# A change to a kernel

A Trainium2 kernel in raw Bass. Each change is traced through the code before it is run; then its result is given, and at the end why.

## The inputs

From the reference program:

~~~python
kernel_name = 'mk_adj_preln_d2_adj_r2_4b2689'
~~~

The reference program's inputs, by name, type and shape:

~~~text
x: float32 [4096, 128]
adj: float32 [4096, 4096]
L0_gnn_kernel: float32 [128, 128]
L0_gnn_bias: float32 [128]
L0_gnn_beta: float32 [4096]
L1_gnn_W_msg: float32 [128, 128]
L1_gnn_b_msg: float32 [128]
L1_gnn_W_q: float32 [128, 128]
L1_gnn_W_k: float32 [128, 128]
L1_gnn_gate_bias: float32 []
L1_gnn_W_upd: float32 [256, 128]
L1_gnn_b_upd: float32 [128]
L1_gnn_ln_gamma: float32 [128]
L1_gnn_ln_beta: float32 [128]
~~~

## The kernel

This version passes the check below. Parts that the changes do not touch are left out, as marked.

~~~python
import concourse.bass as bass
from concourse import mybir
from contextlib import ExitStack
P = 128
N = 4096
F = 128
CHUNKS = N // P
BLOCKS = 4
W = N // BLOCKS
HALF = 512
# ... lines 11 to 22 stand in the diff
NS, NN = len(SPLIT_IN_GROUP), len(NATIVE_IN_GROUP)
SPLIT0 = [c for c in range(CHUNKS) if c % GROUP in SPLIT_IN_GROUP]
NATIVE0 = [c for c in range(CHUNKS) if c % GROUP in NATIVE_IN_GROUP]
NSPLIT = len(SPLIT0)
POOL0 = [c for c in SPLIT0 if c % GROUP in LO_BY_POOL]
DVE0 = [c for c in SPLIT0 if c % GROUP in LO_BY_DVE]
DVE1 = [c for c in range(CHUNKS) if c % GROUP in HI_BY_DVE]
ACT1 = [c for c in range(CHUNKS) if c not in DVE1]
LN_EPS = 1e-5
F32 = mybir.dt.float32
F32R = mybir.dt.float32r
ALU = mybir.AluOpType
ACT = mybir.ActivationFunctionType
class Slots:
    def __init__(self, start, project, residual, shift, relu, turn, turned, message, msg_copy, msg_lo,
                 msg_turn, m_hi, m_lo):
        self.start, self.project, self.residual, self.shift, self.relu = start, project, residual, shift, relu
        self.turn, self.turned, self.message, self.msg_copy, self.msg_lo = turn, turned, message, msg_copy, msg_lo
        self.msg_turn, self.m_hi, self.m_lo = msg_turn, m_hi, m_lo
IN_LAYER0 = Slots([1, 15], project=0, residual=3, shift=5, relu=5, turn=4, turned=7, message=6, msg_copy=9,
# ... lines 43 to 49 stand in the diff
def gnn_kernel(nc, x, adj_t, weights, rows, cols, out):
    ctx = ExitStack()
    with ctx:
        def sb(name, shape, dt=F32):
            return ctx.enter_context(nc.sbuf_tensor(name, shape, dt))
        def pb(name, shape):
            return ctx.enter_context(nc.psum_tensor(name, shape, F32))
# ... lines 57 to 66 stand in the diff
        hq_lo = sb("hq_lo", [P, HQ], F32R)
        x1 = sb("x1", [P, CHUNKS, F])
        u1 = sb("u1", [P, CHUNKS, F])
        msg_hi = sb("msg_hi", [P, CHUNKS, F], F32R)
# ... lines 71 to 76 stand in the diff
        msgt_f = sb("msgt_f", [P, HALF])
        node_c = sb("node_c", [P, HALF])
        fin_rows = [node_a[:, :, :], msgt_f[:, :].rearrange("p (a f) -> p a f", a=SUBS)]
        fin_out = [node_b[:, :], node_c[:, :]]
        w_sb = sb("w_sb", [P, 6, F])
        W0, WMSG, WU_H, WU_A, WQ_T, WK_T = (w_sb[:, k, :] for k in range(6))
        rows_sb = sb("rows_sb", [P, 4 * F + 1])
        BIAS0, B_UPD, GAMMA, BETA_LN = (rows_sb[:, k * F:(k + 1) * F] for k in range(4))
        GATE_BIAS = rows_sb[:, 4 * F:4 * F + 1]
        cols_sb = sb("cols_sb", [P, CHUNKS + 1])
        B_MSG = cols_sb[:, CHUNKS:CHUNKS + 1]
        g_hi = sb("g_hi", [P, F], F32R)
        g_lo = sb("g_lo", [P, F], F32R)
        ident = sb("ident", [P, P])
        ones = sb("ones", [P, 1])
        minus_half = sb("minus_half", [P, GROUP])
        eps = sb("eps", [P, GROUP])
        stats_sb = sb("stats_sb", [P, 2 * SUBS, 6])
        mean_var_sb = sb("mean_var_sb", [P, 2 * SUBS, 2])
        ve_sb = sb("ve_sb", [P, 3, 2 * SUBS])
        def ln_half(hb):
            rows_h = slice(hb * SUBS, (hb + 1) * SUBS)
# ... lines 99 to 112 stand in the diff
        w_landed = sem("w_landed")
        rows_landed = sem("rows_landed")
        cols_landed = sem("cols_landed")
        adj_landed = [sem(f"adj_landed{r}") for r in range(RING)]
        consts_ready = sem("consts_ready")
        ident_zeroed = sem("ident_zeroed")
        ident_ready = sem("ident_ready")
        bn_done = sem("bn_done")
        stats_ready = sem("stats_ready")
        eps_added = sem("eps_added")
# ... lines 123 to 128 left out
        g_ready = sem("g_ready")
        g_hi_ready = sem("g_hi_ready")
        g_lo_ready = sem("g_lo_ready")
        diag_added = sem("diag_added")
        deg_added = sem("deg_added")
        adj_hi_ready = sem("adj_hi_ready")
        adj_lo_pool = sem("adj_lo_pool")
        adj_lo_dve = sem("adj_lo_dve")
        adj_used = sem("adj_used")
# ... lines 138 to 155 left out
        sig_ready = sem("sig_ready")
        squared = sem("squared")
        gate_ready = sem("gate_ready")
        gate_hi_act = sem("gate_hi_act")
        gate_hi_dve = sem("gate_hi_dve")
        gate_lo_ready = sem("gate_lo_ready")
        gate_used = sem("gate_used")
        updated = sem("updated")
        summed = sem("summed")
        frelu_ready = sem("frelu_ready")
# ... lines 166 to 171 stand in the diff
            return ap[:, e * P:(e + 1) * P]
        def half(ap, k):
            return ap[:, k * HALF:(k + 1) * HALF]
        def h_split(c, part):
            return part[:, SPLIT0.index(c) * F:(SPLIT0.index(c) + 1) * F]
        def half_nodes(ap, b, hb):
            return ap[:, bass.ds(b * (W // P) + hb * SUBS, SUBS), :]
        def half_cols(ap, b, hb):
            return ap[:, bass.ds(b * W + hb * HALF, HALF)]
        def pair_of(c):
            return (c // 2) % RING
# ... lines 183 to 188 stand in the diff
            else:
                eng.wait_ge(adj_lo_dve, b * len(DVE0) + DVE0.index(c) + 1)
        def wait_gate_hi(eng, b, c):
            if c in ACT1:
                eng.wait_ge(gate_hi_act, b * len(ACT1) + ACT1.index(c) + 1)
            else:
                eng.wait_ge(gate_hi_dve, b * len(DVE1) + DVE1.index(c) + 1)
        def prev(b, c, back, first):
            if first and c < back:
                return None
            return b * CHUNKS + (c - back + 1)
# ... lines 200 to 219 stand in the diff
                    load(0, b, p)
            for p in range(PAIRS):
                load(1, 0, p, first=True)
            def store(b, hb):
                sp.wait_ge(scaled, 3 * (2 * b + hb + 1))
                dst = out[bass.ds(2 * b + hb, 1)].rearrange("o p n -> (o p) n")
                sp.dma_start(dst, fin_out[hb]).then_inc(out_stored, 16)
            with sp.Fori(1, BLOCKS) as b:
                for p in range(PAIRS):
                    load(1, b, p)
                    for hb in range(2):
                        if p == (FIN_START[hb] + SL_FNORM + 3) // 2 + RING:
                            store(b - 1, hb)
            for hb in range(2):
                store(BLOCKS - 1, hb)
            sp.wait_ge(out_stored, 16 * HALVES)
        @block.tensor
        def _(pe):
            def split_products(dst, w_hi, w_lo, m_hi, m_lo, start, stop, before_lo=None):
                for k, (wt, mv) in enumerate([(w_hi, m_hi), (w_lo, m_hi), (w_hi, m_lo)]):
                    if k == 2 and before_lo is not None:
                        before_lo()
                    for hf in range(2):
                        mm = pe.matmul(half(dst, hf), wt, mv(hf), start=start and k == 0, stop=stop and k == 2)
                return mm
            pe.wait_ge(w_landed, 16)
            pe.matmul(SCR0[:, 0:F], WQ_T, WK_T, start=True, stop=True).then_inc(g_ready, 1)
            def tile0(b, c, first):
                if first and c % GROUP == 0:
                    pe.wait_ge(h_ready, c // GROUP + 1)
# ... lines 250 to 256 stand in the diff
                        mm = pe.matmul(half(agg_ps, hf), h_f32[:, NATIVE0.index(c), :],
                                       half(adj[:, pair_of(c), c % 2, :], hf), start=start, stop=stop)
                else:
                    s = SPLIT0.index(c)
                    if start and not first:
# ... lines 262 to 269 stand in the diff
                for hb in range(2):
                    at, r = slot - sl.start[hb], 2 * b + hb
# ... lines 272 to 278 stand in the diff
                        else:
                            pe.wait_ge(g_lo_ready, 1)
                        if hb == 0:
                            for e in range(W // P):
                                pe.matmul(SCR1[:, e:e + 1], sub(deg_block, e), ones[:, 0:1], start=True, stop=True)
                        for e in range(SUBS):
                            mm = pe.matmul(sub(SCR0, e), sub(agg_sb, hb * SUBS + e), W0, start=True, stop=True)
                        mm.then_inc(projected, 1)
                    if at == sl.turn:
                        pe.wait_ge(h2_ready, r + 1)
                        for e in range(SUBS):
                            mm = pe.transpose(sub(SCR0, e), node_a[:, e, :], ident[:, :])
                        mm.then_inc(h2_turned, 1)
                    if at == sl.message:
                        pe.wait_ge(h2t_ready, r + 1)
                        pe.matmul(SCR1, WMSG, node_b[:, :], start=True, stop=True).then_inc(msgt_ready, 1)
                        for e in range(SUBS):
                            mm = pe.matmul(sub(SCR0, e), sub(node_b, e), WU_H, start=True, stop=True)
                        mm.then_inc(msgt_ready, 1)
                    if at == sl.msg_turn:
                        pe.wait_ge(u1_ready, r + 1)
                        pe.wait_ge(msgt_copied, 2 * (r + 1))
                        for e in range(SUBS):
                            mm = pe.transpose(sub(SCR0, e), sub(msgt_f, e), ident[:, :])
                        mm.then_inc(msg_turned, 1)
            def query(b_next):
                for k, (wt, mv) in enumerate([(g_hi, msgt_hi), (g_lo, msgt_hi), (g_hi, msgt_lo)]):
                    for hf in range(2):
                        mm = pe.matmul(half(scr, hf), wt[:, :], half_cols(mv, b_next, hf), start=k == 0, stop=k == 2)
                mm.then_inc(q_ready, 1)
            def logits(b, c, first):
                if c == 0:
                    pe.wait_ge(q_lo_ready, b + 1)
                if first and c in (0, 24, 28):
                    pe.wait_ge(msgt_split, HALVES if c == 28 else HALVES - 1 if c == 24 else HALVES - 2)
                free = prev(b, c, 2, first)
                if free is not None:
                    pe.wait_ge(sig_ready, free)
                par = b % 2
                split_products(logit_ps[:, c % 2, :], sub(msgt_hi, c), sub(msgt_lo, c),
                               lambda hf: half_cols(hq_hi, par, hf),
                               lambda hf: half_cols(hq_lo, par, hf), True, True).then_inc(logit_ready, 1)
            def aggregate(b, c, first):
                t = b * CHUNKS + c
                if c == 0:
                    pe.wait_ge(sum_copied, 2 * (BLOCKS + b))
                if first and c in (0, 24, 28):
# ... lines 326 to 333 stand in the diff
                    at, r = slot - start[hb], 2 * b + hb
                    if at == SL_UPDATE:
                        pe.wait_ge(sum_copied, 2 * (BLOCKS + b + 1))
                        pe.wait_ge(q_lo_ready, b + 2)
                        for e in range(SUBS):
                            mm = pe.matmul(sub(half(scr, hb), e), sub(agg_sb, hb * SUBS + e), WU_A, start=True, stop=True)
                        mm.then_inc(updated, 1)
            for c in range(CHUNKS):
                tile0(0, c, True)
            pe.wait_ge(ident_ready, 1)
            with pe.Fori(1, BLOCKS) as b:
# ... lines 345 to 349 left out
            for c in range(CHUNKS):
                logits(0, c, True)
                if c >= LAG:
                    aggregate(0, c - LAG, True)
                epilogue0(BLOCKS - 1, c, IN_LAYER1)
# ... lines 355 to 357 left out
            with pe.Fori(1, BLOCKS) as b:
                for c in range(CHUNKS):
                    logits(b, c, False)
                    if c >= LAG:
                        aggregate(b, c - LAG, False)
                    else:
                        aggregate(b - 1, CHUNKS - LAG + c, False)
                    epilogue1(b - 1, c)
                    if c == SL_Q:
                        pe.wait_ge(summed, 2 * b)
                        query((b + 1) % BLOCKS)
            for c in range(CHUNKS - LAG, CHUNKS):
                aggregate(BLOCKS - 1, c, False)
            for slot in range(SL_FNORM + 2):
                epilogue1(BLOCKS - 1, slot, FIN_START_LAST)
        @block.scalar
        def _(act):
            act.dma_start(rows_sb[:, :], rows.partition_broadcast(P)).then_inc(rows_landed, 16)
            act.dma_start(cols_sb[:, :], cols).then_inc(cols_landed, 16)
            act.dma_start(w_sb[:, :, :], weights).then_inc(w_landed, 16)
            def h_group(g):
                _, _, _, rstd, shift = ln_group(g)
                act.wait_ge(shift_ready, g + 1)
                for k in range(GROUP):
                    c = g * GROUP + k
                    dst = (h_f32[:, NATIVE0.index(c), :] if c in NATIVE0
                           else u1[:, g * NS + SPLIT_IN_GROUP.index(k), :])
                    i = act.activation(dst, x1[:, c, :], ACT.Relu, bias=shift[:, k:k + 1], scale=rstd[:, k:k + 1])
                i.then_inc(h_ready, 1)
                act.wait_ge(h_ready, g + 1)
                act.activation(hq_hi[:, g * NS * F:(g + 1) * NS * F],
                               u1[:, g * NS:(g + 1) * NS, :].rearrange("p a f -> p (a f)"),
# ... lines 390 to 400 stand in the diff
                for hf in halves:
                    act.activation(half(agg_sb, hf), half(agg_ps, hf), ACT.Copy).then_inc(sum_copied, 1)
            def epilogue0(b, slot, sl):
                for hb in range(2):
                    at, r = slot - sl.start[hb], 2 * b + hb
                    if at == sl.relu:
                        act.wait_ge(shift_ready, N_GROUPS + r + 1)
                        _, _, _, rstd, shift = ln_half(hb)
                        for e in range(SUBS):
                            i = act.activation(node_a[:, e, :], x1[:, bass.ds(b * (W // P) + hb * SUBS + e, 1), :],
                                               ACT.Relu, bias=shift[:, e:e + 1], scale=rstd[:, e:e + 1])
                        i.then_inc(h2_ready, 1)
                    if at == sl.turned:
                        act.wait_ge(h2_turned, r + 1)
                        act.activation(node_b[:, :], SCR0, ACT.Copy).then_inc(h2t_ready, 1)
                    if at == sl.msg_copy:
# ... lines 417 to 420 left out
                    if at == sl.m_hi:
                        act.wait_ge(msg_turned, r + 1)
                        act.activation(half_nodes(msg_hi, b, hb),
                                       SCR0.rearrange("p (a f) -> p a f", a=SUBS), ACT.Copy).then_inc(msg_hi_ready, 1)
            def q_hi(b_next):
                act.wait_ge(q_ready, b_next + 1)
                act.activation(hq_hi[:, bass.ds((b_next % 2) * W, W)], scr[:, :], ACT.Copy).then_inc(q_hi_ready, 1)
            def square(b, c):
                landed(act, 1, b, c)
                pair = adj[:, pair_of(c), :, :]
# ... lines 431 to 449 stand in the diff
                    at, r = slot - start[hb], 2 * b + hb
                    if at == SL_FRELU:
                        act.wait_ge(summed, r + 1)
                        act.activation(fin_rows[hb], fin_rows[hb], ACT.Relu).then_inc(frelu_ready, 1)
                    if at == SL_FNORM:
                        act.wait_ge(shift_ready, N_GROUPS + HALVES + r + 1)
                        _, _, _, rstd, shift = ln_half(hb)
                        for e in range(SUBS):
                            i = act.activation(sub(fin_out[hb], e), fin_rows[hb][:, e, :], ACT.Identity,
# ... lines 459 to 469 stand in the diff
                for c in range(CHUNKS):
                    if c in SPLIT0:
                        adj_hi(b, c, False)
                    if c == 0:
                        copy_sums(adj_used, b * CHUNKS)
                    epilogue0(b - 1, c, IN_LAYER0)
            copy_sums(adj_used, BLOCKS * CHUNKS)
            act.wait_ge(rows_landed, 16)
            q_hi(0)
            square(0, 0)
            for c in range(CHUNKS):
                sigmoid(0, c, True)
                if c - 1 in ACT1:
                    gate_hi(0, c - 1, True)
                if c % 2 == 0 and c + 2 < CHUNKS:
                    square(0, c + 2)
                epilogue0(BLOCKS - 1, c, IN_LAYER1)
                if c == SL_Q_HI:
                    q_hi(1)
            with act.Fori(1, BLOCKS) as b:
                for c in range(CHUNKS):
                    if c == 0:
# ... lines 492 to 500 stand in the diff
                        square(b, c + 2)
                    epilogue1(b - 1, c)
                    if c == SL_Q_HI:
                        q_hi(b + 1)
# ... lines 505 to 511 stand in the diff
        @block.vector
        def _(dve):
            dve.memset(ones[:, :], 1.0).then_inc(consts_ready, 1)
            dve.memset(minus_half[:, :], -0.5).then_inc(consts_ready, 1)
            dve.memset(eps[:, :], LN_EPS).then_inc(consts_ready, 1)
            def partial_stats(parts, ln):
                for k, part in enumerate(parts):
                    i = dve.bn_stats(ln[0][:, k, :], part)
                i.then_inc(bn_done, 1)
# ... lines 521 to 528 left out
            def layer_shift(n, ln):
                dve.wait_ge(rstd_ready, n + 1)
                dve.scalar_tensor_tensor(out=ln[4], in0=ln[1][:, :, 0], scalar=-1.0,
                                         in1=ln[3], op0=ALU.mult, op1=ALU.mult).then_inc(shift_ready, 1)
            def x_stats(g):
                dve.wait_ge(x_landed[g], 16)
                layer_stats([x1[:, g * GROUP + k, :] for k in range(GROUP)], g, ln_group(g))
            def h_lo(g):
                dve.wait_ge(h_hi_ready, g + 1)
                cols_g = slice(g * NS * F, (g + 1) * NS * F)
# ... lines 539 to 578 stand in the diff
                    if at == sl.residual:
                        dve.wait_ge(projected, r + 1)
                        if hb == 0:
                            dve.reciprocal(inv_deg[:, :], SCR1[:, 0:W // P]).then_inc(inv_ready, 1)
                            dve.wait_ge(inv_ready, b + 1)
                            if b == 0:
                                dve.wait_ge(bias_added, N_GROUPS)
                        for e in range(SUBS):
                            c = b * (W // P) + hb * SUBS + e
                            i = dve.scalar_tensor_tensor(
                                out=x1[:, c, :], in0=sub(SCR0, e), scalar=inv_deg[:, hb * SUBS + e:hb * SUBS + e + 1],
                                in1=x1[:, c, :], op0=ALU.mult, op1=ALU.add)
                        i.then_inc(x1_ready, 1)
                        dve.wait_ge(x1_ready, r + 1)
                        layer_stats([x1[:, b * (W // P) + hb * SUBS + e, :] for e in range(SUBS)], N_GROUPS + r,
                                    ln_half(hb))
                    if at == sl.shift:
                        layer_shift(N_GROUPS + r, ln_half(hb))
                    if at == sl.msg_copy:
                        dve.wait_ge(msgt_ready, 2 * r + 2)
                        dve.tensor_tensor(half_nodes(u1, b, hb), SCR0.rearrange("p (a f) -> p a f", a=SUBS),
                                          B_UPD.unsqueeze(1).broadcast_to([P, SUBS, F]), ALU.add).then_inc(u1_ready, 1)
                    if at == sl.msg_lo:
                        dve.wait_ge(msgt_copied, 2 * (r + 1))
                        dve.tensor_tensor(half_cols(msgt_lo, b, hb), msgt_f[:, :],
                                          half_cols(msgt_hi, b, hb).bitcast(F32), ALU.subtract).then_inc(msgt_split, 1)
                    if at == sl.m_lo:
                        dve.wait_ge(msg_hi_ready, r + 1)
                        dve.tensor_tensor(half_nodes(msg_lo, b, hb), SCR0.rearrange("p (a f) -> p a f", a=SUBS),
                                          half_nodes(msg_hi, b, hb).bitcast(F32), ALU.subtract).then_inc(msg_split, 1)
            def q_lo(b_next):
                dve.wait_ge(q_hi_ready, b_next + 1)
                at = bass.ds((b_next % 2) * W, W)
                dve.tensor_tensor(hq_lo[:, at], scr[:, :], hq_hi[:, at].bitcast(F32),
                                  ALU.subtract).then_inc(q_lo_ready, 1)
            def gates(b, c):
# ... lines 615 to 636 stand in the diff
                    if at == SL_SUM:
                        dve.wait_ge(updated, r + 1)
                        dve.tensor_tensor(fin_rows[hb], half(scr, hb).rearrange("p (a f) -> p a f", a=SUBS),
                                          half_nodes(u1, b, hb), ALU.add).then_inc(summed, 1)
                    if at == SL_FSTATS:
                        dve.wait_ge(frelu_ready, r + 1)
                        partial_stats([fin_rows[hb][:, e, :] for e in range(SUBS)], ln_half(hb))
                        if isinstance(b, int):
                            dve.wait_ge(bn_done, N_GROUPS + HALVES + r + 1)
                            whole_stats(SUBS, ln_half(hb))
                    if at == SL_FSTATS + 1 and not isinstance(b, int):
# ... lines 648 to 658 stand in the diff
                        epilogue0(b - 1, c, IN_LAYER0)
            q_lo(0)
# ... lines 661 to 667 stand in the diff
                if c == SL_Q_LO:
                    q_lo(1)
            with dve.Fori(1, BLOCKS) as b:
                for c in range(CHUNKS):
                    stats_wait(b - 1, c)
                    gates(b, c)
                    if c >= 1:
                        gate_lo(b, c - 1)
# ... lines 676 to 682 stand in the diff
            gate_lo(BLOCKS - 1, CHUNKS - 1)
            for slot in range(SL_FNORM + 2):
                epilogue1(BLOCKS - 1, slot, FIN_START_LAST)
        @block.gpsimd
        def _(pool):
            pool.memset(ident[:, :], 0.0).then_inc(ident_zeroed, 1)
            pool.wait_ge(ident_zeroed, 1)
            pool.affine_select(out=ident[:, :], in_=ident[:, :], compare_op=ALU.not_equal, fill=1.0, base=0,
                               pattern=[[-1, P]], channel_multiplier=1).then_inc(ident_ready, 1)
            pool.wait_ge(consts_ready, 3)
            def inv_std(n, ln):
                rows_n = ln[2].shape[1]
                pool.wait_ge(stats_ready, n + 1)
# ... lines 696 to 711 stand in the diff
                    pool.wait_ge(h_ready, g + 1)
                    here = x1[:, g * GROUP:(g + 1) * GROUP, :]
                    pool.tensor_tensor(here, here, BIAS0.unsqueeze(1).broadcast_to([P, GROUP, F]),
                                       ALU.add).then_inc(bias_added, 1)
# ... lines 716 to 722 stand in the diff
            for hb in range(2):
                inv_std(N_GROUPS + 2 * (BLOCKS - 1) + hb, ln_half(hb))
            def output_step(step, y, other, r):
                pool.tensor_tensor(y, y, other, [ALU.mult, ALU.add, ALU.add][step]).then_inc(scaled, 1)
                if step < 2:
                    pool.wait_ge(scaled, 3 * r + step + 1)
            with pool.Fori(0, BLOCKS) as b:
                for hb in range(2):
                    r = 2 * b + hb
                    inv_std(N_GROUPS + HALVES + r, ln_half(hb))
                    y = fin_out[hb].rearrange("p (a f) -> p a f", a=SUBS)
                    pool.wait_ge(norm_ready, r + 1)
                    output_step(0, y, GAMMA.unsqueeze(1).broadcast_to([P, SUBS, F]), r)
                    output_step(1, y, BETA_LN.unsqueeze(1).broadcast_to([P, SUBS, F]), r)
                    output_step(2, y, half_nodes(x1, b, hb), r)
def kernel(x, adj, L0_gnn_kernel, L0_gnn_bias, L0_gnn_beta, L1_gnn_W_msg, L1_gnn_b_msg, L1_gnn_W_q, L1_gnn_W_k,
# ... lines 739 to 744 left out
    groups = CHUNKS // GROUP
    arrays = {
        "in_x": a(x).reshape(groups, GROUP, P, F).transpose(0, 2, 1, 3),
        "in_adj_t": a(adj).reshape(BLOCKS, W, PAIRS, 2, P).transpose(0, 2, 4, 3, 1),
        "in_weights": _np.stack([a(L0_gnn_kernel), a(L1_gnn_W_msg), a(L1_gnn_W_upd)[:F], a(L1_gnn_W_upd)[F:],
# ... lines 750 to 758 left out
    out = nc.dram_tensor("out_0", (2 * BLOCKS, P, HALF), _mybir.dt.float32, kind="ExternalOutput").ap()
    gnn_kernel(nc, *args, out)
    got = _run(nc, [arrays], core_ids=[0]).results[0]["out_0"]
    return got.reshape(2 * BLOCKS, P, SUBS, F).transpose(0, 2, 1, 3).reshape(N, F)
~~~

## The check

Each version is built for the chip and then run in the instruction-level simulator with its race detector on. The run must end, and the outputs must be finite and agree with the reference within bounds. A version can fail by a data race, a semaphore race, a deadlock, NaN or inf, wrong values, a read of memory that it has not written, or a refusal by the build. The simulator fills memory that was never written with NaN and refuses most reads of bytes that still belong to an earlier tile. The race detector takes semaphore waits and drains, with what follows from them, as order. Queue order serves between TensorE's matmuls and transposes, except in the row-tile case below; on another engine it does not order a compute instruction's write after an earlier compute instruction's read, whatever the distance. It also counts as data races, when nothing orders them, two engines on one PSUM bank and 32-partition quadrant, reads included; two matmuls from different row tiles of one tiling mode into one bank and quadrant; and two Pool instructions in which different Q7 cores both read or both write the same 16 partitions, the cores being counted from each operand's start partition. A wait on an engine's compute instruction covers its earlier compute instructions. Most reads of SBUF or PSUM bytes last written under another tensor's name are refused, padding included.

## Change 1, to the kernel above

~~~diff
--- before.py
+++ after.py
@@ -11,12 +11,13 @@
 SUBS = HALF // P
 PAIRS = CHUNKS // 2
 RING = 4
-GATE_RING = 4
-SPLIT_RING = 2
-LAG = 2
+SIG_RING = 2
+HI_RING = 4
+LO_RING = 2
+LAG = 3
 GROUP = 8
-LO_BY_POOL = [1, 2, 4, 5, 7]
-LO_BY_DVE = [3]
+LO_BY_POOL = [1, 3, 4, 6, 7]
+LO_BY_DVE = []
 SPLIT_IN_GROUP = sorted(LO_BY_POOL + LO_BY_DVE)
 HI_BY_DVE = [1, 4, 6]
 NATIVE_IN_GROUP = [k for k in range(GROUP) if k not in SPLIT_IN_GROUP]
@@ -43,7 +44,7 @@
                   msg_lo=10, msg_turn=8, m_hi=11, m_lo=12)
 IN_LAYER1 = Slots([1, 12], project=0, residual=1, shift=2, relu=3, turn=4, turned=5, message=6, msg_copy=7,
                   msg_lo=8, msg_turn=8, m_hi=9, m_lo=10)
-FIN_START = [2, 12]
+FIN_START = [3, 13]
 FIN_START_LAST = [0, 1]
 (SL_UPDATE, SL_SUM, SL_FRELU, SL_FSTATS, SL_FSHIFT, SL_FNORM) = 1, 2, 3, 4, 6, 7
 SL_Q, SL_Q_HI, SL_Q_LO = 24, 25, 26
@@ -57,10 +58,9 @@
         def sem(name):
             return ctx.enter_context(nc.semaphore(name))
         adj = sb("adj", [P, RING, 2, W])
-        gate = sb("gate", [P, GATE_RING, W])
-        tile_hi = sb("tile_hi", [P, SPLIT_RING, W], F32R)
-        tile_lo = sb("tile_lo", [P, SPLIT_RING, W], F32R)
-        deg_block = gate[:, 3, :]
+        sig = sb("sig", [P, SIG_RING, W])
+        tile_hi = sb("tile_hi", [P, HI_RING, W], F32R)
+        tile_lo = sb("tile_lo", [P, LO_RING, W], F32R)
         h_f32 = sb("h_f32", [P, len(NATIVE0), F])
         HQ = max(2 * W, NSPLIT * F)
         hq_hi = sb("hq_hi", [P, HQ], F32R)
@@ -71,6 +71,7 @@
         msg_lo = sb("msg_lo", [P, CHUNKS, F], F32R)
         msgt_hi = sb("msgt_hi", [P, N], F32R)
         msgt_lo = sb("msgt_lo", [P, N], F32R)
+        deg_block = sig[:, 1, :]
         agg_sb = sb("agg_sb", [P, W])
         node_a = sb("node_a", [P, SUBS, F])
         node_b = sb("node_b", [P, HALF])
@@ -99,14 +100,14 @@
             return (stats_sb[:, rows_h, :], mean_var_sb[:, rows_h, :], ve_sb[:, 0, rows_h], ve_sb[:, 1, rows_h],
                     ve_sb[:, 2, rows_h])
         def ln_group(g):
-            room = gate[:, 0, 11 * GROUP * g:11 * GROUP * (g + 1)]
+            room = agg_sb[:, 11 * GROUP * g:11 * GROUP * (g + 1)]
             return (room[:, 0:6 * GROUP].rearrange("p (k s) -> p k s", s=6),
                     room[:, 6 * GROUP:8 * GROUP].rearrange("p (k s) -> p k s", s=2),
                     room[:, 8 * GROUP:9 * GROUP], room[:, 9 * GROUP:10 * GROUP], room[:, 10 * GROUP:11 * GROUP])
         inv_deg = sb("inv_deg", [P, W // P])
         agg_ps = pb("agg_ps", [P, W])
         logit_ps = pb("logit_ps", [P, 2, W])
-        deg_sum = logit_ps[:, 1, :]
+        deg_sum = logit_ps[:, :, :]
         scr = pb("scr", [P, W])
         SCR0, SCR1 = scr[:, 0:HALF], scr[:, HALF:W]
         x_landed = [sem(f"x_landed{g}") for g in range(CHUNKS // GROUP)]
@@ -166,6 +167,7 @@
         norm_ready = sem("norm_ready")
         scaled = sem("scaled")
         out_stored = sem("out_stored")
+        DEG_STEPS = PAIRS + 1
         N_GROUPS = CHUNKS // GROUP
         HALVES = 2 * BLOCKS
         def sub(ap, e):
@@ -183,6 +185,18 @@
         def landed(eng, layer, b, c):
             eng.wait_ge(adj_landed[pair_of(c)],
                         (b + layer * BLOCKS) * (16 * PAIRS // RING) + 16 * (c // 2 // RING + 1))
+        def diagonal_ready(eng, b, c, first):
+            landed(eng, 0, b, c)
+            p = c // 2
+            if first and p < 2:
+                eng.wait_ge(diag_added, 2 * p + 2)
+            elif not first or p >= 2:
+                eng.wait_ge(deg_added, b * DEG_STEPS + p - 1)
+        def place_free(eng, b, s, ring, first):
+            if s >= ring:
+                eng.wait_ge(adj_used, b * CHUNKS + SPLIT0[s - ring] + 1)
+            elif not first:
+                eng.wait_ge(adj_used, (b - 1) * CHUNKS + SPLIT0[s - ring] + 1)
         def wait_adj_lo(eng, b, c):
             if c in POOL0:
                 eng.wait_ge(adj_lo_pool, b * len(POOL0) + POOL0.index(c) + 1)
@@ -200,20 +214,21 @@
         block = ctx.enter_context(nc.Block())
         @block.sync
         def _(sp):
-            for g in range(N_GROUPS):
-                sp.dma_start(x1[:, g * GROUP:(g + 1) * GROUP, :], x[g]).then_inc(x_landed[g], 16)
             def load(layer, b, p, first=False):
                 done = b * CHUNKS + 2 * (p - RING) + 2
                 if first and p < RING:
                     if layer == 1:
                         sp.wait_ge(adj_used, BLOCKS * CHUNKS + done)
+                        sp.wait_ge(deg_added, BLOCKS * DEG_STEPS - RING - 1 + p + (p == RING - 1))
                 elif layer == 0:
-                    sp.wait_ge(adj_used, done)
+                    sp.wait_ge(adj_used, done + (3 if p == RING else 1))
                 else:
-                    sp.wait_ge(gate_ready, done)
+                    sp.wait_ge(gate_lo_ready, done)
                 src = adj_t[bass.ds(b, 1), p].rearrange("o p g i -> (o p) g i")
                 sp.dma_start(adj[:, p % RING, :, :], src).then_inc(adj_landed[p % RING], 16)
             for p in range(PAIRS):
+                if p < N_GROUPS:
+                    sp.dma_start(x1[:, p * GROUP:(p + 1) * GROUP, :], x[p]).then_inc(x_landed[p], 16)
                 load(0, 0, p, first=True)
             with sp.Fori(1, BLOCKS) as b:
                 for p in range(PAIRS):
@@ -250,7 +265,7 @@
                     pe.wait_ge(h_lo_ready, c // GROUP + 1)
                 start, stop = c == 0, c == CHUNKS - 1
                 if c in NATIVE0:
-                    pe.wait_ge(deg_added, b * (CHUNKS - 1) + max(c, 1))
+                    diagonal_ready(pe, b, c, first)
                     for hf in range(2):
                         if start and not first:
                             pe.wait_ge(sum_copied, 2 * (b - 1) + hf + 1)
@@ -262,8 +277,8 @@
                         pe.wait_ge(sum_copied, 2 * b)
                     pe.wait_ge(adj_hi_ready, b * NSPLIT + s + 1)
                     mm = split_products(agg_ps, h_split(c, hq_hi), h_split(c, hq_lo),
-                                        lambda hf: half(tile_hi[:, s % SPLIT_RING, :], hf),
-                                        lambda hf: half(tile_lo[:, s % SPLIT_RING, :], hf), start, stop,
+                                        lambda hf: half(tile_hi[:, s % HI_RING, :], hf),
+                                        lambda hf: half(tile_lo[:, s % LO_RING, :], hf), start, stop,
                                         lambda: wait_adj_lo(pe, b, c))
                 mm.then_inc(adj_used, 1)
             def epilogue0(b, slot, sl):
@@ -272,7 +287,7 @@
                     if at == sl.project:
                         pe.wait_ge(sum_copied, 2 * b + 2)
                         if hb == 0:
-                            pe.wait_ge(deg_added, (b + 1) * (CHUNKS - 1))
+                            pe.wait_ge(deg_added, (b + 1) * DEG_STEPS)
                         if not (isinstance(b, int) and b == 0 and hb == 0):
                             pe.wait_ge(msg_split, r)
                             pe.wait_ge(msgt_copied, 2 * r)
@@ -326,8 +341,8 @@
                     pe.wait_ge(msg_split, HALVES if c == 28 else HALVES - 1 if c == 24 else HALVES - 2)
                 wait_gate_hi(pe, b, c)
                 split_products(agg_ps, msg_hi[:, c, :], msg_lo[:, c, :],
-                               lambda hf: half(tile_hi[:, c % SPLIT_RING, :], hf),
-                               lambda hf: half(tile_lo[:, c % SPLIT_RING, :], hf), c == 0, c == CHUNKS - 1,
+                               lambda hf: half(tile_hi[:, c % HI_RING, :], hf),
+                               lambda hf: half(tile_lo[:, c % LO_RING, :], hf), c == 0, c == CHUNKS - 1,
                                lambda: pe.wait_ge(gate_lo_ready, t + 1)).then_inc(gate_used, 1)
             def epilogue1(b, slot, start=FIN_START):
                 for hb in range(2):
@@ -390,11 +405,9 @@
                                ACT.Copy).then_inc(h_hi_ready, 1)
             def adj_hi(b, c, first):
                 s = SPLIT0.index(c)
-                act.wait_ge(deg_added, b * (CHUNKS - 1) + max(c, 1))
-                if not (first and s < SPLIT_RING):
-                    before = SPLIT0[s - SPLIT_RING] if s >= SPLIT_RING else SPLIT0[s - SPLIT_RING] - CHUNKS
-                    act.wait_ge(adj_used, b * CHUNKS + before + 1)
-                act.activation(tile_hi[:, s % SPLIT_RING, :], adj[:, pair_of(c), c % 2, :],
+                diagonal_ready(act, b, c, first)
+                place_free(act, b, s, HI_RING, first)
+                act.activation(tile_hi[:, s % HI_RING, :], adj[:, pair_of(c), c % 2, :],
                                ACT.Copy).then_inc(adj_hi_ready, 1)
             def copy_sums(done, count, halves=(0, 1)):
                 act.wait_ge(done, count)
@@ -431,19 +444,19 @@
                 act.activation(pair, pair, ACT.Square).then_inc(squared, 1)
             def sigmoid(b, c, first):
                 act.wait_ge(logit_ready, b * CHUNKS + c + 1)
-                free = prev(b, c, GATE_RING, first)
+                free = prev(b, c, SIG_RING, first)
                 if free is not None:
-                    act.wait_ge(gate_lo_ready, free)
-                if first and c == 3:
+                    act.wait_ge(gate_ready, free)
+                if first and c == 1:
                     act.wait_ge(projected, HALVES - 1)
-                act.activation(gate[:, c % GATE_RING, :], logit_ps[:, c % 2, :], ACT.Sigmoid,
+                act.activation(sig[:, c % SIG_RING, :], logit_ps[:, c % 2, :], ACT.Sigmoid,
                                bias=GATE_BIAS, scale=float(F) ** -0.5).then_inc(sig_ready, 1)
-            def gate_hi(b, c, first):
+            def gate_hi(b, c, first=False):
                 act.wait_ge(gate_ready, b * CHUNKS + c + 1)
-                free = prev(b, c, SPLIT_RING, first)
+                free = prev(b, c, HI_RING, first)
                 if free is not None:
                     act.wait_ge(gate_used, free)
-                act.activation(tile_hi[:, c % SPLIT_RING, :], gate[:, c % GATE_RING, :],
+                act.activation(tile_hi[:, c % HI_RING, :], adj[:, pair_of(c), c % 2, :],
                                ACT.Copy).then_inc(gate_hi_act, 1)
             def epilogue1(b, slot, start=FIN_START):
                 for hb in range(2):
@@ -459,11 +472,12 @@
                                                bias=shift[:, e:e + 1], scale=rstd[:, e:e + 1])
                         i.then_inc(norm_ready, 1)
             h_group(0)
-            act.wait_ge(g_ready, 1)
-            act.activation(g_hi[:, :], SCR0[:, 0:F], ACT.Copy).then_inc(g_hi_ready, 1)
             for c in range(CHUNKS):
-                if c % GROUP == 0 and c // GROUP + 1 < N_GROUPS:
-                    h_group(c // GROUP + 1)
+                if c in (1, 3, 5):
+                    h_group(c // 2 + 1)
+                if c == 5:
+                    act.wait_ge(g_ready, 1)
+                    act.activation(g_hi[:, :], SCR0[:, 0:F], ACT.Copy).then_inc(g_hi_ready, 1)
                 if c in SPLIT0:
                     adj_hi(0, c, True)
             with act.Fori(1, BLOCKS) as b:
@@ -492,9 +506,9 @@
                         square(b, 0)
                     sigmoid(b, c, False)
                     if c - 1 in ACT1:
-                        gate_hi(b, c - 1, False)
+                        gate_hi(b, c - 1)
                     if c == 0 and CHUNKS - 1 in ACT1:
-                        gate_hi(b - 1, CHUNKS - 1, False)
+                        gate_hi(b - 1, CHUNKS - 1)
                     if c == LAG - 1:
                         copy_sums(gate_used, b * CHUNKS)
                     if c % 2 == 0 and c + 2 < CHUNKS:
@@ -505,7 +519,7 @@
                     if c == CHUNKS - 2:
                         act.wait_ge(out_stored, 32 * b)
             if CHUNKS - 1 in ACT1:
-                gate_hi(BLOCKS - 1, CHUNKS - 1, False)
+                gate_hi(BLOCKS - 1, CHUNKS - 1)
             copy_sums(gate_used, BLOCKS * CHUNKS)
             for slot in range(SL_FNORM + 2):
                 epilogue1(BLOCKS - 1, slot, FIN_START_LAST)
@@ -539,40 +553,49 @@
                 dve.tensor_tensor(hq_lo[:, cols_g], u1[:, g * NS:(g + 1) * NS, :].rearrange("p a f -> p (a f)"),
                                   hq_hi[:, cols_g].bitcast(F32), ALU.subtract).then_inc(h_lo_ready, 1)
             x_stats(0)
-            x_stats(1)
             layer_shift(0, ln_group(0))
-            x_stats(2)
-            layer_shift(1, ln_group(1))
-            x_stats(3)
-            layer_shift(2, ln_group(2))
-            layer_shift(3, ln_group(3))
-            h_lo(0)
-            dve.wait_ge(g_hi_ready, 1)
-            dve.tensor_tensor(g_lo[:, :], SCR0[:, 0:F], g_hi[:, :].bitcast(F32), ALU.subtract).then_inc(g_lo_ready, 1)
             dve.wait_ge(cols_landed, 16)
             dve.wait_ge(ident_ready, 1)
-            def add_degree(b, c):
-                landed(dve, 0, b, c)
-                here = adj[:, pair_of(c), c % 2, :]
-                if c // (W // P) == b:
-                    e = c % (W // P)
-                    dve.scalar_tensor_tensor(out=sub(here, e), in0=ident[:, :], scalar=cols_sb[:, c:c + 1],
-                                             in1=sub(here, e), op0=ALU.mult, op1=ALU.add).then_inc(diag_added, 1)
-                    dve.wait_ge(diag_added, c + 1)
-                if c == 0:
+            landed(dve, 0, 0, 0)
+            def add_beta(p):
+                for c in (2 * p, 2 * p + 1):
+                    at = sub(adj[:, pair_of(c), c % 2, :], c % (W // P))
+                    dve.scalar_tensor_tensor(out=at, in0=ident[:, :], scalar=cols_sb[:, c:c + 1], in1=at,
+                                             op0=ALU.mult, op1=ALU.add).then_inc(diag_added, 1)
+            def add_degree(b, p):
+                here = adj[:, p % RING, :, :]
+                if (p + 1) // (W // P // 2) == b and p + 1 < PAIRS:
+                    landed(dve, 0, b, 2 * p + 2)
+                    add_beta(p + 1)
+                if p in (0, PAIRS - 1):
                     return
-                before = adj[:, pair_of(0), 0, :] if c == 1 else deg_sum
-                if b or c > 1:
-                    dve.wait_ge(deg_added, b * (CHUNKS - 1) + c - 1)
-                dst = deg_sum if c < CHUNKS - 1 else deg_block
-                if c == CHUNKS - 1 and b > 0:
+                landed(dve, 0, b, 2 * p)
+                if p // (W // P // 2) == b:
+                    dve.wait_ge(diag_added, 2 * p + 2)
+                done = b * DEG_STEPS + p - 1
+                if done:
+                    dve.wait_ge(deg_added, done)
+                dve.tensor_tensor(deg_sum, adj[:, 0, :, :] if p == 1 else deg_sum, here,
+                                  ALU.add).then_inc(deg_added, 1)
+            def finish_degrees(b):
+                last = adj[:, (PAIRS - 1) % RING, :, :]
+                landed(dve, 0, b, CHUNKS - 1)
+                if b == BLOCKS - 1:
+                    dve.wait_ge(diag_added, CHUNKS)
+                if b > 0:
                     dve.wait_ge(projected, 2 * b - 1)
-                dve.tensor_tensor(dst, before, here, ALU.add).then_inc(deg_added, 1)
+                dve.wait_ge(deg_added, (b + 1) * DEG_STEPS - 3)
+                dve.tensor_tensor(deg_block, deg_sum[:, 0, :], last[:, 0, :], ALU.add).then_inc(deg_added, 1)
+                dve.wait_ge(deg_added, (b + 1) * DEG_STEPS - 2)
+                dve.tensor_tensor(deg_block, deg_block, last[:, 1, :], ALU.add).then_inc(deg_added, 1)
+                dve.wait_ge(deg_added, (b + 1) * DEG_STEPS - 1)
+                dve.tensor_tensor(deg_block, deg_sum[:, 1, :], deg_block, ALU.add).then_inc(deg_added, 1)
             def adj_lo(b, c):
                 s = SPLIT0.index(c)
                 dve.wait_ge(adj_hi_ready, b * NSPLIT + s + 1)
-                dve.tensor_tensor(tile_lo[:, s % SPLIT_RING, :], adj[:, pair_of(c), c % 2, :],
-                                  tile_hi[:, s % SPLIT_RING, :].bitcast(F32), ALU.subtract).then_inc(adj_lo_dve, 1)
+                place_free(dve, b, s, LO_RING, b == 0)
+                dve.tensor_tensor(tile_lo[:, s % LO_RING, :], adj[:, pair_of(c), c % 2, :],
+                                  tile_hi[:, s % HI_RING, :].bitcast(F32), ALU.subtract).then_inc(adj_lo_dve, 1)
             def epilogue0(b, slot, sl):
                 for hb in range(2):
                     at, r = slot - sl.start[hb], 2 * b + hb
@@ -615,22 +638,25 @@
                 t = b * CHUNKS + c
                 dve.wait_ge(squared, b * PAIRS + c // 2 + 1)
                 dve.wait_ge(sig_ready, t + 1)
-                g = gate[:, c % GATE_RING, :]
-                dve.tensor_tensor(g, g, adj[:, pair_of(c), c % 2, :], ALU.mult).then_inc(gate_ready, 1)
+                g = adj[:, pair_of(c), c % 2, :]
+                dve.tensor_tensor(g, g, sig[:, c % SIG_RING, :], ALU.mult).then_inc(gate_ready, 1)
             def stats_wait(b, slot):
                 for hb in range(2):
                     if slot == FIN_START[hb] + SL_FSTATS + 1:
                         dve.wait_ge(bn_done, N_GROUPS + HALVES + 2 * b + hb + 1)
-            def gate_hi(b, c, first):
+            def gate_hi(b, c, first=False):
                 dve.wait_ge(gate_ready, b * CHUNKS + c + 1)
-                free = prev(b, c, SPLIT_RING, first)
+                free = prev(b, c, HI_RING, first)
                 if free is not None:
                     dve.wait_ge(gate_used, free)
-                dve.tensor_copy(tile_hi[:, c % SPLIT_RING, :], gate[:, c % GATE_RING, :]).then_inc(gate_hi_dve, 1)
-            def gate_lo(b, c):
+                dve.tensor_copy(tile_hi[:, c % HI_RING, :], adj[:, pair_of(c), c % 2, :]).then_inc(gate_hi_dve, 1)
+            def gate_lo(b, c, first=False):
                 wait_gate_hi(dve, b, c)
-                dve.tensor_tensor(tile_lo[:, c % SPLIT_RING, :], gate[:, c % GATE_RING, :],
-                                  tile_hi[:, c % SPLIT_RING, :].bitcast(F32), ALU.subtract).then_inc(gate_lo_ready, 1)
+                free = prev(b, c, LO_RING, first)
+                if free is not None:
+                    dve.wait_ge(gate_used, free)
+                dve.tensor_tensor(tile_lo[:, c % LO_RING, :], adj[:, pair_of(c), c % 2, :],
+                                  tile_hi[:, c % HI_RING, :].bitcast(F32), ALU.subtract).then_inc(gate_lo_ready, 1)
             def epilogue1(b, slot, start=FIN_START):
                 for hb in range(2):
                     at, r = slot - start[hb], 2 * b + hb
@@ -648,11 +674,24 @@
                         whole_stats(SUBS, ln_half(hb))
                     if at == SL_FSHIFT:
                         layer_shift(N_GROUPS + HALVES + r, ln_half(hb))
+            add_beta(0)
+            h_lo(0)
             for b in range(BLOCKS):
                 for c in range(CHUNKS):
-                    if b == 0 and c % GROUP == SUBS and c // GROUP + 1 < N_GROUPS:
-                        h_lo(c // GROUP + 1)
-                    add_degree(b, c)
+                    if b == 0 and c % 2 == 0 and c // 2 < N_GROUPS - 1:
+                        g = c // 2 + 1
+                        x_stats(g)
+                        layer_shift(g, ln_group(g))
+                    if b == 0 and c in (3, 5, 7):
+                        h_lo(c // 2)
+                    if b == 0 and c == 6:
+                        dve.wait_ge(g_hi_ready, 1)
+                        dve.tensor_tensor(g_lo[:, :], SCR0[:, 0:F], g_hi[:, :].bitcast(F32),
+                                          ALU.subtract).then_inc(g_lo_ready, 1)
+                    if c % 2 == 0:
+                        add_degree(b, c // 2)
+                    if c == CHUNKS - 1:
+                        finish_degrees(b)
                     if c - 1 in DVE0:
                         adj_lo(b, c - 1)
                     if b:
@@ -661,7 +700,7 @@
             for c in range(CHUNKS):
                 gates(0, c)
                 if c >= 1:
-                    gate_lo(0, c - 1)
+                    gate_lo(0, c - 1, True)
                 if c in DVE1:
                     gate_hi(0, c, True)
                 epilogue0(BLOCKS - 1, c, IN_LAYER1)
@@ -676,7 +715,7 @@
                     else:
                         gate_lo(b - 1, CHUNKS - 1)
                     if c in DVE1:
-                        gate_hi(b, c, False)
+                        gate_hi(b, c)
                     epilogue1(b - 1, c)
                     if c == SL_Q_LO:
                         q_lo(b + 1)
@@ -696,16 +735,18 @@
                 pool.tensor_tensor(ln[2], ln[1][:, :, 1], eps[:, 0:rows_n], ALU.add).then_inc(eps_added, 1)
                 pool.wait_ge(eps_added, n + 1)
                 pool.tensor_tensor(ln[3], ln[2], minus_half[:, 0:rows_n], ALU.pow).then_inc(rstd_ready, 1)
-            def adj_lo(b, c):
+            def adj_lo(b, c, first):
                 s = SPLIT0.index(c)
                 pool.wait_ge(adj_hi_ready, b * NSPLIT + s + 1)
-                pool.tensor_tensor(tile_lo[:, s % SPLIT_RING, :], adj[:, pair_of(c), c % 2, :],
-                                   tile_hi[:, s % SPLIT_RING, :].bitcast(F32), ALU.subtract).then_inc(adj_lo_pool, 1)
-            for g in range(N_GROUPS):
-                inv_std(g, ln_group(g))
+                place_free(pool, b, s, LO_RING, first)
+                pool.tensor_tensor(tile_lo[:, s % LO_RING, :], adj[:, pair_of(c), c % 2, :],
+                                   tile_hi[:, s % HI_RING, :].bitcast(F32), ALU.subtract).then_inc(adj_lo_pool, 1)
+            inv_std(0, ln_group(0))
             for c in range(CHUNKS):
+                if c % 2 == 0 and c // 2 + 1 < N_GROUPS:
+                    inv_std(c // 2 + 1, ln_group(c // 2 + 1))
                 if c in POOL0:
-                    adj_lo(0, c)
+                    adj_lo(0, c, True)
                 if c % GROUP == GROUP - 1:
                     g = c // GROUP
                     pool.wait_ge(rows_landed, 16)
@@ -716,7 +757,7 @@
             with pool.Fori(1, BLOCKS) as b:
                 for c in range(CHUNKS):
                     if c in POOL0:
-                        adj_lo(b, c)
+                        adj_lo(b, c, False)
                     for hb in range(2):
                         if c == IN_LAYER0.start[hb] + IN_LAYER0.residual:
                             inv_std(N_GROUPS + 2 * (b - 1) + hb, ln_half(hb))
~~~

### Trace

1. Hunks in order.
 - Constants: GATE_RING/SPLIT_RING become SIG_RING=2, HI_RING=4, LO_RING=2; LAG=3; every split residual goes to Pool (`LO_BY_DVE = []`); FIN_START=[3,13].
 - `gate` becomes `sig` (2 rows); tile_hi has 4 rows, tile_lo 2; deg_block is `sig[:, 1, :]`.
 - ln_group moves to agg_sb; deg_sum spans all of logit_ps.
 - DEG_STEPS=17; new diagonal_ready and place_free.
 - SP: x loads interleave with adj loads, with new wait counts.
 - PE, ACT, DVE and Pool use the new rings; the gate product lands in adj in place.
 - DVE: the degree sum runs per pair (add_beta, add_degree, finish_degrees); the prologue is interleaved with the tiles.

2. Space and operands. The gate block shrinks by two rows of W and tile_hi grows by two, h_f32 grows by 512 columns and hq_hi and hq_lo shrink by 512 each, so the SBUF sum does not grow. PSUM stays at 2+4+2 banks. `deg_sum + here` has one PSUM input and an fp32 PSUM output. In finish_degrees each instruction also has one PSUM input or none, and deg_block is SBUF. These are legal VectorE operands.

3. ln_group in agg_sb: 4·88=352 of 1024 columns. Does copy_sums overwrite live statistics? It first waits adj_used 32. Tile 24 needed h_ready 4, which follows shift_ready 4 and, before it, rstd_ready 4. All readers are done.

4. Count of degree steps. p=1..14 gives 14, finish gives 3, total 17. Step p raises deg_added to 17b+p; finish waits 17b+14, +15, +16. DEG_STEPS agrees.

5. Does an adj slot get overwritten before the degree sum has read it? Load p=4 waits adj_used 32b+5, so tile 4 is used; tile 4 (p=2) needed deg_added 17b+1, the step that reads pairs 0 and 1. Load p=5 waits 32b+5 too. For the next block, p=2 waits 32b−1: tile 30, pair 15, needed step 14. p=3 waits 32b+1: tile 0 of block b needed deg_added 17b−1, the finish step that reads `last[:, 1, :]`. Layer 1's first loads wait 63, 64, 65 and 67. The reuse direction is sound.

6. Does the degree sum wait for the data it reads? In block 0, `landed(dve, 0, 0, 0)` precedes add_beta(0), and add_degree(0,0) does `landed(dve, 0, b, 2 * p + 2)` for pair 1. Pair 0 is covered there.
 Block 1, p=0: `(p + 1) // 4 == b` is 0 == 1, false, and then `if p in (0, PAIRS - 1): return`. No wait is executed.
 Block 1, p=1: 2//4=0, false; `landed(dve, 0, b, 2 * p)` is c=2, pair_of=1, so adj_landed[1] only. The wait on deg_added is 17, DVE's own earlier step. Then `adj[:, 0, :, :] if p == 1 else deg_sum` reads slot 0, which holds pair 0 of block 1. adj_landed[0] is not waited for. The removed `landed(dve, 0, b, c)` at the head of the old add_degree did that for c=0.

7. Can another wait supply it? DVE between finish_degrees(0) and (b=1, c=2): adj_lo is empty because DVE0 is empty; epilogue0(0, c, IN_LAYER0) starts at 1 with residual 3, so DVE's first action is slot 4, after the read. The call at c=2 also comes after add_degree. finish_degrees(0) waits adj_landed[3] for block 0. Nothing concerns pair 0 of block 1.
 On the SP side, load(0,1,0) waits adj_used 32−6+1=27 and load(0,1,1) waits 29; both lie before block 1's tile 0 is used, so the issue of pair 1 does not imply pair 0 has landed. Only load p=3 waits 33, which passes through PE's landed wait; p=1 does not.
 Blocks 2 and 3 repeat it: p+1=1 or 2 gives 0, never b.

8. Could the landing of pair 1 carry pair 0's? Both are 128-partition DMAs from one queue, and the Trainium skill describes the semaphore increment as a strongly ordered write on each SDMA engine, so with 16 engines on each the chip may happen to order them. Yet the skill's rule is that DMAs are not ordered by sharing a queue or engine, completion is not FIFO per issuer, and the ordering to rely on is the DMA's own completion semaphore. The detector counts semaphore waits and their consequences. Pair 0's write into `adj[:, 0, :, :]` is therefore unordered with DVE's read.

9. deg_sum against logits: logits(0,0) writes logit_ps before the project wait. It waits q_lo_ready 1, and q_lo(0) is issued on DVE after finish_degrees(3); a wait on an engine's compute instruction covers its earlier compute instructions. Ordered.

10. deg_block against sigmoid: sigmoid at first c=1 waits projected 7. PE's r=6 degree matmuls precede that increment, at slot 1, after logits(0,1), which needs no sigmoid. No cycle.

11. Prologue. ACT c=1 needs shift_ready 2, given by DVE at c=0 with Pool's inv_std(1) at c=0. ACT c=5 computes g_hi after h_group(3), whose shift comes at DVE c=4; DVE waits for it at c=6. h_lo(1) at c=3 needs ACT c=1. No cycle appears.

12. Layer 1. gate_lo(c) runs at iteration c+1 and waits gate_used of c−2; PE does that aggregate at iteration c+1 after logits(c+1), which needs sig_ready of c−1. sigmoid(c) waits gate_ready of c−2, the product that reads sig. Reloading waits gate_lo_ready, which follows gate_hi and the product, so in-place adj is safe. copy_sums at c=2 meets aggregate(b−1,31) at PE iteration 2. LAG=3 fits.

13. Forecast. The one open place is the p=1 degree step in blocks 1 to 3, where adj slot 0 is read with a wait on adj_landed[1] alone. No wait on any printed path orders it, on any schedule, so a data race should be reported in block 1. The remaining doubt is whether the later DMA's completion is accepted as covering the earlier one.

Verdict before the run: it fails with a data race (chance of passing: 20 in 100).

### Result

The version passed the check.

## Why change 1 passed

A near version failed with a data race:

~~~text
RaceCondition: Single-core race (core 0)
WRITE(adj) without proper synchronization with prior op READ(adj) which is DVE instruction #268, but this WRITE is only synchronized with DVE instructions through #264. The current op is SDMA packets on HWDGE queue of SP (qSPDynamicHW) engines 0,1,2,3,4,5,6,7,8,9,10,11,12,13,14,15 (#69 on engine 0).
Prior Instruction I-3738 : DVE TensorTensor wait:S[deg_added]>=63 out=[dt.float32@logit_ps_set:[[2048, 128], [1, 2048]]] in=[dt.float32@logit_ps_set:[[2048, 128], [1, 2048]], dt.float32@adj_set+2048:[[8192, 128], [1, 2048]]] op=AluOpType.add  update:S[deg_added]++1
[cut]
~~~

From that version to this one:

~~~diff
--- before.py
+++ after.py
@@ -220,4 +220,5 @@
                     if layer == 1:
                         sp.wait_ge(adj_used, BLOCKS * CHUNKS + done)
+                        sp.wait_ge(deg_added, BLOCKS * DEG_STEPS - RING - 1 + p + (p == RING - 1))
                 elif layer == 0:
                     sp.wait_ge(adj_used, done + (3 if p == RING else 1))
~~~

The easiest break is the handover of the adj ring to layer 1. `load(1, 0, 1, first=True)` overwrites slot 1, which held pair 13 of block 3. Its older wait, `sp.wait_ge(adj_used, BLOCKS * CHUNKS + done)`, is 128 − 4 = 124. That proves tile 27 was used, and its `diagonal_ready` needs only deg_added 51 + 12 = 63, the sum over pair 12. The sum over pair 13 waits for 63 and raises the count to 64, so it may still be reading.

The near version lacked the second wait. Its message names this read: `wait:S[deg_added]>=63`, input `adj_set+2048`, which is slot 1. The overwriting load is likely p = 1. Here `sp.wait_ge(deg_added, BLOCKS * DEG_STEPS - RING - 1 + p + (p == RING - 1))` gives 63, 64, 65 and 67. Those are the last reads of slots 0 to 3; 67 is the second finish step, the last to read `last`.

The slot-0 read in blocks 1 to 3 is likely ordered by DMA completion. Pairs 0 and 1 are 128-partition loads from SP, so k = 16 each. The Trainium skill's DMA page says the semaphore increment lands only after every earlier write from that SDMA engine. The full count on `adj_landed[1]` therefore covers pair 0.

On a chip. No chip run of this version is shown, and a pass in the simulator leaves that open.

The trace in hindsight. Step 8 went wrong. It stated the deciding fact, that the increment is "a strongly ordered write on each SDMA engine", then set it aside with "DMAs are not ordered by sharing a queue or engine". That warning concerns a DMA issued without waiting for an earlier one's completion, and completions where the later DMA uses fewer engines. Here DVE waits for the full count of the later load. Both loads use `src = adj_t[bass.ds(b, 1), p].rearrange("o p g i -> (o p) g i")` with 128 partitions outermost, so k is 16 on both and the same 16 engines serve them. Applying that to `landed(dve, 0, b, 2 * p)` at p = 1 closes the read before any run. Step 13 rests on step 8 and falls with it.

Steps 6 and 7 are right that DVE has no direct wait on `adj_landed[0]` there. Step 5's counts 63, 64, 65 and 67 recount correctly, though it did not say that adj_used alone stops one sum short for slot 1.

To carry over. When a change drops a wait on one DMA, check whether a full-count wait on a later DMA from the same queue that uses the same SDMA engines already covers it. When a second engine also reads a ring slot, check that the reload's wait counts that engine's last read.
